# A change to a kernel

A Trainium2 kernel in raw Bass. Each change is traced through the code before it is run; then its result is given, and at the end why.

## The inputs

From the reference program:

~~~python
kernel_name = 'mk_recurrent_d4_jaxref_r8_cec5b2'
~~~

The reference program's inputs, by name, type and shape:

~~~text
L0_attn_x: float32 [4, 512, 128]
L0_attn_gamma: float32 [128]
L0_attn_Wq: float32 [128, 1024]
L0_attn_Wkv: float32 [128, 128]
L0_attn_q_scale: float32 [64]
L0_attn_k_scale: float32 [64]
L0_attn_null_kv: float32 [2, 2, 64]
L0_attn_Wout: float32 [1024, 128]
L0_ffn_Wg: float32 [8, 128]
L0_ffn_bg: float32 [8]
L0_ffn_bias: float32 [8]
L0_ffn_W1: float32 [8, 512, 128]
L0_ffn_b1: float32 [8, 512]
L0_ffn_W2: float32 [8, 128, 512]
L0_ffn_b2: float32 [8, 128]
L0_ffn_Ws1: float32 [512, 128]
L0_ffn_bs1: float32 [512]
L0_ffn_Ws2: float32 [128, 512]
L0_ffn_bs2: float32 [128]
L1_attn_Wq: float32 [16, 128, 64]
L1_attn_Wk: float32 [16, 128, 64]
L1_attn_Wv: float32 [16, 128, 64]
L1_attn_Wo: float32 [16, 64, 128]
L1_attn_bq: float32 [16, 64]
L1_attn_bk: float32 [16, 64]
L1_attn_bv: float32 [16, 64]
L1_attn_bo: float32 [128]
L1_ffn_gate_w: float32 [128, 8]
L1_ffn_gate_b: float32 [8]
L1_ffn_sw1: float32 [1, 128, 256]
L1_ffn_sb1: float32 [1, 256]
L1_ffn_sw2: float32 [1, 128, 128]
L1_ffn_sb2: float32 [1, 128]
L1_ffn_rw1: float32 [8, 128, 256]
L1_ffn_rb1: float32 [8, 256]
L1_ffn_rw2: float32 [8, 128, 128]
L1_ffn_rb2: float32 [8, 128]
L2_attn_ln_g: float32 [128]
L2_attn_ln_b: float32 [128]
L2_attn_m1_Win: float32 [128, 256]
L2_attn_m1_Wconv: float32 [128, 4]
L2_attn_m1_bconv: float32 [128]
L2_attn_m1_Wx: float32 [128, 36]
L2_attn_m1_Wdt: float32 [4, 128]
L2_attn_m1_bdt: float32 [128]
L2_attn_m1_Alog: float32 [128, 16]
L2_attn_m1_Dp: float32 [128]
L2_attn_m1_Wout: float32 [128, 64]
L2_attn_m2_Win: float32 [128, 256]
L2_attn_m2_Wconv: float32 [128, 4]
L2_attn_m2_bconv: float32 [128]
L2_attn_m2_Wx: float32 [128, 36]
L2_attn_m2_Wdt: float32 [4, 128]
L2_attn_m2_bdt: float32 [128]
L2_attn_m2_Alog: float32 [128, 16]
L2_attn_m2_Dp: float32 [128]
L2_attn_m2_Wout: float32 [128, 64]
L2_ffn_Wqkv: float32 [6, 128, 3072]
L2_ffn_q_scale: float32 [6, 64]
L2_ffn_k_scale: float32 [6, 64]
L2_ffn_Wo: float32 [6, 1024, 128]
L2_ffn_ln_g: float32 [6, 128]
L2_ffn_ln_b: float32 [6, 128]
L2_ffn_W1: float32 [6, 128, 682]
L2_ffn_b1: float32 [6, 682]
L2_ffn_W2: float32 [6, 341, 128]
L2_ffn_b2: float32 [6, 128]
L3_attn_qkv_weights: float32 [128, 384]
L3_ffn_gate_w: float32 [128, 8]
L3_ffn_w1: float32 [8, 128, 512]
L3_ffn_w2: float32 [8, 512, 128]
~~~

## The kernel

This version passes the check below. Parts that the changes do not touch are left out, as marked.

~~~python
import numpy as np
import concourse.bass as bass
from concourse import mybir
from contextlib import ExitStack
ALU = mybir.AluOpType
ACT = mybir.ActivationFunctionType
F32 = mybir.dt.float32
BF16 = mybir.dt.bfloat16
U32 = mybir.dt.uint32
AX_X = mybir.AxisListType.X
P = 128
BATCH, SEQ, D = 4, 512, 128
TILES = SEQ // P
NT = BATCH * TILES
HEADS, DH = 16, 64
PAIRS = HEADS // 2
LN_EPS = 1e-5
EXPERTS = 8
CREDIT = 4
# ... lines 20 to 27 left out
    def sb(name, shape, dt=F32):
        return stack.enter_context(nc.sbuf_tensor(f"{tag}_{name}", shape, dt))
# ... lines 30 to 42 left out
        self.eng, self.sem, self.n = eng, semaphore, 0
    def done(self, ins):
        self.n += 1
        ins.then_inc(self.sem, 1)
# ... lines 47 to 55 left out
        sb, sem, _ = scope(nc, stack, "load")
# ... lines 57 to 73 left out
def norm_stage(g, tag):
    nc = g.nc
    with ExitStack() as stack:
        sb, sem, _ = scope(nc, stack, tag)
# ... lines 78 to 85 left out
        turned = sem("turned")
# ... lines 87 to 89 left out
        def _(dve):
# ... lines 91 to 98 left out
            for n in range(NT):
                nc.vector.tensor_scalar(g.xn[:, n], g.x[:, n], mv[:, n, 0:1], rstd[:, n:n + 1],
                                        ALU.subtract, ALU.mult).then_inc(xn_ready, 1)
# ... lines 102 to 106 left out
        def _(pe):
            for b in range(BATCH):
# ... lines 109 to 114 left out
                ins.then_inc(turned, 1)
        @block.scalar
        def _(act):
            for b in range(BATCH):
                act.wait_ge(turned, b + 1)
                nc.scalar.copy(g.xnT[:, b * SEQ:(b + 1) * SEQ], g.ps[:, b % 2]).then_inc(copied, 1)
class Softmax:
    def __init__(self, g, sb, sem, steps, keys, q, k, v, mask, collect, copier):
        self.g, self.nc, self.steps = g, g.nc, steps
        self.keys = keys
        self.q, self.k, self.v = q, k, v
        self.mask = mask
        self.collect = collect
        self.copier = copier
# ... lines 129 to 139 left out
        self.turned = sem("turned")
        self.copied = sem("copied")
        self.pv_done = sem("pv_done")
        self.collected = sem("collected")
# ... lines 144 to 150 left out
    def pe_scores(self, pe, b, n):
        if n >= self.steps:
            return
        nc, nk, mask = self.nc, self.keys(n), self.mask(n)
        s = self.banks(n % 3)
        pe.wait_ge(self.probs_ready, self.at(b, max(n - (1 if nk > 512 else 2), 0)))
        for c0 in range(0, nk, 512):
            c1 = min(c0 + 512, nk)
# ... lines 159 to 166 left out
    def pe_turn(self, pe, b, n):
# ... lines 168 to 170 left out
        for c, c0, rows in self.chunks(n):
# ... lines 172 to 175 left out
        ins.then_inc(self.turned, 1)
    def pe_pv(self, pe, b, n):
# ... lines 178 to 180 left out
        pe.wait_ge(self.collected, self.at(b, n - 1))
        chunks = self.chunks(n)
        for c, c0, rows in chunks:
# ... lines 184 to 204 left out
    def copy_turned(self, eng, copy, b, n):
        eng.wait_ge(self.turned, self.at(b, n + 1))
        eng.wait_ge(self.pv_done, self.at(b, n - 1))
        bank, nk = self.banks(3 + n % 2), self.keys(n)
        full, rows = nk // P * P, nk % P
# ... lines 210 to 225 left out
    def probabilities(self, act, b, n):
        if n < self.steps:
            nk = self.keys(n)
            act.wait_ge(self.negmax_ready, self.at(b, n + 1))
            act.wait_ge(self.turned, self.at(b, max(n - 2, 0)))
# ... lines 231 to 242 left out
    def pool(self, pool, b):
        for n in range(self.steps):
            nk = self.keys(n)
            pool.wait_ge(self.rinv_ready, self.at(b, n + 1))
            self.nc.gpsimd.tensor_tensor(self.p[:, n % 3, 0:nk], self.p[:, n % 3, 0:nk],
                                         self.rinv[:, n:n + 1].broadcast_to([P, nk]), ALU.mult).then_inc(self.scaled, 1)
class PairSoftmax:
    TURN_BANK, TURN_BANKS, PV_BANK = 4, 3, 7
    def __init__(self, g, sb, sem, units, keys, lane, q, k, v, mask_before, mask_after, collect, collector, every, copiers):
        self.g, self.nc, self.units = g, g.nc, units
        self.keys, self.lane = keys, lane
        self.q, self.k, self.v = q, k, v
        self.mask_before, self.mask_after = mask_before, mask_after
        self.collect, self.collector, self.every = collect, collector, every
        self.copiers = copiers
# ... lines 258 to 268 left out
        self.turned = sem("turned")
        self.copied = (sem("copied0"), sem("copied1"))
        self.pv_done = sem("pv_done")
        self.collected = sem("collected")
    def at(self, b, k):
        return CREDIT + b * self.units + k
    def at2(self, b, k):
        return CREDIT + b * 2 * self.units + k
# ... lines 277 to 294 left out
    def pe_scores(self, pe, b, n):
# ... lines 296 to 305 left out
        after = self.mask_after(n) if self.mask_after is not None else None
        m0 = nk - after[2] if after is not None else nk
        for i, (c0, c1) in enumerate(pieces):
# ... lines 309 to 311 left out
        if after is not None:
            spread, mask, width = after
# ... lines 314 to 320 left out
    def pe_turn(self, pe, b, n):
# ... lines 322 to 329 left out
        for h in range(2):
# ... lines 331 to 336 left out
            ins.then_inc(self.turned, 1)
    def pe_pv(self, pe, b, n):
# ... lines 339 to 342 left out
        pe.wait_ge(self.collected, self.at(b, n // self.every * self.every))
# ... lines 344 to 366 left out
    def copy_turned(self, eng, copy, b, n, h):
        if n < 0:
            return
        eng.wait_ge(self.turned, self.at2(b, 2 * n + h + 1))
        eng.wait_ge(self.pv_done, self.at(b, n - 1))
        full = min(self.chunks(n), 4) * P
        ins = copy(self.pT[:, n % 2, h, 0:full], self.g.ps[:, self.turn_bank(n, h), 0:full])
# ... lines 374 to 389 left out
    def probabilities(self, act, b, n):
        if n < self.units:
            act.wait_ge(self.negmax_ready, self.at(b, n + 1))
            act.wait_ge(self.turned, self.at2(b, 2 * max(n - 2, 0)))
# ... lines 394 to 399 left out
    def scalar(self, act, b):
        self.probabilities(act, b, 0)
        self.probabilities(act, b, 1)
        for n in range(self.units + 1):
            self.probabilities(act, b, n + 2)
            if n < self.units:
                for h in range(2):
                    if self.copiers[h] == "act":
                        self.copy_turned(act, self.nc.scalar.copy, b, n, h)
            if n >= 1 and self.collector == "act":
                self.collect(act, b, n - 1)
    def pool(self, pool, b):
        for n in range(self.units):
            nk = self.keys(n)
            pool.wait_ge(self.rinv_ready, self.at(b, n + 1))
            self.nc.gpsimd.tensor_tensor(self.p[:, n % 3, :, 0:nk], self.p[:, n % 3, :, 0:nk],
                                         self.rinv[:, n].unsqueeze(2).broadcast_to([P, 2, nk]),
                                         ALU.mult).then_inc(self.scaled, 1)
PIECE = 256
class OutProduct:
    def __init__(self, g, sb, sem, oT, wo):
        self.g, self.nc, self.oT, self.wo = g, g.nc, oT, wo
        self.s_ready = sem("s_ready")
        self.s_copied = sem("s_copied")
    def tensor(self, pe, b):
        nc, g = self.nc, self.g
        for t in range(TILES):
            pe.wait_ge(self.s_copied, CREDIT + b * TILES + t - 1)
            for c in range(PAIRS):
                ins = nc.tensor.matmul(g.ps[:, t % 2, 0:D], self.oT[:, c, t * P:(t + 1) * P], self.wo[:, c],
                                       start=(c == 0), stop=(c == PAIRS - 1))
            ins.then_inc(self.s_ready, 1)
        pe.wait_ge(self.s_copied, CREDIT + (b + 1) * TILES)
def l0_attn_stage(g):
    nc = g.nc
# ... lines 435 to 441 stand in the diff
        wq = sb("wq", [P, HD])
        wkv = sb("wkv", [P, 2 * DH])
        wo = sb("wo", [P, PAIRS, D])
        gamma = sb("gamma", [P, 1])
        qks = sb("qks", [P, 3])
        null_kv = sb("null_kv", [NULLS, 2 * DH])
# ... lines 448 to 452 left out
        xb = sb("xb", [P, KC * P])
        qb = sb("qb", [P, SEQ])
        kraw = sb("kraw", [P, KC, DH])
# ... lines 456 to 470 stand in the diff
        pre = once("pre")
        zeroed = once("zeroed")
# ... lines 473 to 485 left out
        sq_ready = sem("sq_ready")
        sq_summed = sem("sq_summed")
# ... lines 488 to 511 stand in the diff
            start_counts(sp, sem)
            w = g.w
            for dst, src in ((null_kv[:, 0:DH], w["L0_attn_null_kv"][0]),
                             (null_kv[:, DH:2 * DH], w["L0_attn_null_kv"][1]), (gamma[:], w["L0_attn_gamma"]),
                             (wkv[:], w["L0_attn_Wkv"]), (wq[:], w["L0_attn_Wq"]), (wo[:], w["L0_attn_Wout"])):
                sp.dma_start(dst, src).then_inc(loaded, 16)
# ... lines 518 to 525 stand in the diff
            for n in range(NT):
                ch.done(nc.vector.bn_stats(stats[:, n], g.xn[:, n]))
            ch.join()
            for n in range(NT):
                ch.done(nc.vector.bn_aggr(mv[:, n], stats[:, n]))
            ch.join()
# ... lines 532 to 539 stand in the diff
                nc.vector.tensor_scalar(xg[:, n], g.xn[:, n], mv[:, n, 0:1], rstd[:, n:n + 1],
                                        ALU.subtract, ALU.mult).then_inc(xg_ready, 1)
            assert ch.n == NK_STEPS, ch.n
            with dve.Fori(0, BATCH) as b:
                ch = Chain(dve, dve_step)
                dve.sem_clear(dve_step)
# ... lines 546 to 552 stand in the diff
                ch.done(nc.vector.tensor_reduce(ss[:, 0, 0:KC], ksq[:], AX_X, ALU.add))
                ch.join()
                nc.vector.tensor_scalar(ss[:, 0, 0:KC], ss[:, 0, 0:KC], 1e-24, None, ALU.max).then_inc(ss_ready, 1)
                def sum_squares(t):
                    for i in (2 * t, 2 * t + 1):
                        dve.wait_ge(sq_ready, CREDIT + b * Q + i + 1)
                        nc.vector.tensor_reduce(ss[:, 1 + t, 8 * (i % 2):8 * (i % 2) + 8],
                                                sq[:, i % 2].rearrange("p (h d) -> p h d", d=DH), AX_X,
                                                ALU.add).then_inc(sq_summed, 1)
                    dve.wait_ge(sq_summed, CREDIT + b * Q + 2 * t + 2)
                    nc.vector.tensor_scalar(ss[:, 1 + t], ss[:, 1 + t], 1e-24, None, ALU.max).then_inc(ss_ready, 1)
                def normalize(t):
                    dve.wait_ge(rn_ready, CREDIT + b * (TILES + 1) + t + 2)
                    dve.wait_ge(q_turned, CREDIT + b * Q + 2 * t - 2)
                    for i in (2 * t, 2 * t + 1):
                        hs = slice(8 * (i % 2), 8 * (i % 2) + 8)
                        nc.vector.tensor_tensor(
                            qn[:, t % 2, 512 * (i % 2):512 * (i % 2) + 512].rearrange("p (h d) -> p h d", d=DH),
                            g.ps[:, i % 4].rearrange("p (h d) -> p h d", d=DH),
                            rn[:, 1 + t, hs].unsqueeze(2).broadcast_to([P, 8, DH]), ALU.mult).then_inc(q_normed, 1)
                sum_squares(0)
                dve.wait_ge(rn_ready, CREDIT + b * (TILES + 1) + 1)
                for half in range(2):
                    nc.vector.tensor_tensor(kd[:, :, half], kraw[:],
                                            rn[:, 0, 0:KC].unsqueeze(2).broadcast_to([P, KC, DH]),
                                            ALU.mult).then_inc(kd_ready, 1)
# ... lines 579 to 589 left out
        def _(pool):
            pool.wait_ge(var_ready, 1)
            nc.gpsimd.tensor_tensor(rstd[:], mv[:, :, 1], g.neghalf[:, 0:NT], ALU.pow).then_inc(rstd_ready, 1)
            pool.wait_ge(zeroed, 1)
# ... lines 594 to 604 stand in the diff
                    nc.gpsimd.tensor_tensor(rn[:, j, 0:n], ss[:, j, 0:n], g.neghalf[:, 0:n], ALU.pow).then_inc(rn_ready, 1)
                at.pool(pool, b)
        @block.tensor
        def _(pe):
            pe.wait_ge(loaded, LOADED)
            pe.wait_ge(pre, NK_STEPS)
            for b in range(BATCH):
# ... lines 612 to 614 left out
                for t in range(TILES):
                    ins = nc.tensor.transpose(g.ps[:, b % 2, t * P:(t + 1) * P], xg[:, b * TILES + t], g.ident[:])
# ... lines 617 to 623 left out
            with pe.Fori(0, BATCH) as b:
                pe.wait_ge(xb_ready, CREDIT + 2 * b + 2)
                for t in range(KC):
                    ins = nc.tensor.matmul(at.banks(6)[:, t * P:(t + 1) * P], xb[:, t * P:(t + 1) * P], wkv[:],
                                           start=True, stop=(t > 0))
                    if t == 0:
                        nc.tensor.matmul(g.ps[:, 6, 0:P], g.ident[0:NULLS, :], null_kv[:], start=False, stop=True)
# ... lines 631 to 634 left out
                for t in range(KC):
                    ins = nc.tensor.transpose(at.banks(6)[:, t * P:(t + 1) * P], kd[:, t].rearrange("p a d -> p (a d)"), g.ident[:])
                ins.then_inc(k_turned, 1)
                for t in range(TILES):
                    for half in range(2):
                        i = 2 * t + half
                        pe.wait_ge(q_normed, CREDIT + b * Q + i + 1)
                        pe.wait_ge(q_copied, CREDIT + b * Q + i - 1)
                        for c in range(4):
                            ins = nc.tensor.transpose(g.ps[:, 4 + half, c * P:(c + 1) * P],
                                                      qn[:, t % 2, (4 * half + c) * P:(4 * half + c + 1) * P], g.ident[:])
# ... lines 646 to 651 left out
                pe.wait_ge(at.collected, at.at(b + 1, 0))
                op.tensor(pe, b)
        @block.scalar
        def _(act):
            act.wait_ge(loaded, LOADED)
            act.wait_ge(zeroed, 1)
# ... lines 658 to 661 left out
            with act.Fori(0, BATCH) as b:
                def copy_queries(t):
# ... lines 664 to 671 stand in the diff
                        act.wait_ge(q_ready, CREDIT + b * Q + i + 1)
                        act.wait_ge(sq_summed, CREDIT + b * Q + i - 1)
                        nc.scalar.activation(sq[:, i % 2], g.ps[:, i % 4], ACT.Square).then_inc(sq_ready, 1)
                    if t == 1:
                        act.wait_ge(k_turned, CREDIT + b + 1)
                        nc.scalar.activation(kT[:], at.banks(6)[:, 0:KC * P], ACT.Copy, scale=qks[:, 2:3]).then_inc(kT_ready, 1)
# ... lines 678 to 684 stand in the diff
    nc = g.nc
    HD = HEADS * DH
    QB = 64
    BLOCKS = SEQ // QB
    with ExitStack() as stack:
        sb, once, sem = scope(nc, stack, "l1a")
        wq, wk, wv = (sb(n, [P, HD]) for n in ("wq", "wk", "wv"))
        wo = sb("wo", [P, PAIRS, D])
        bq, bk = (sb(n, [P, PAIRS]) for n in ("bq", "bk"))
# ... lines 694 to 696 left out
        qz = sb("qz", [P, PAIRS, SEQ // QB, 2, QB])
        kT = sb("kT", [P, PAIRS, SEQ])
        v = sb("v", [P, TILES, HD])
        oT = sb("oT", [P, PAIRS, SEQ])
        loaded = once("loaded")
        bq_scaled = once("bq_scaled")
        zeroed = once("zeroed")
# ... lines 704 to 708 left out
        op = OutProduct(g, sb, sem, oT, wo)
        def collect(act, b, n):
            c, i = n // BLOCKS, n % BLOCKS
# ... lines 712 to 714 left out
            for hf in range(2):
                rows = slice(hf * DH, (hf + 1) * DH)
                ins = nc.scalar.copy(oT[rows, c, i * QB:(i + 1) * QB], g.ps[rows, 6 + n % 2, hf * QB:(hf + 1) * QB])
            ins.then_inc(at.collected, 1)
        at = Softmax(g, sb, sem, steps=PAIRS * BLOCKS, keys=lambda n: QB * (n % BLOCKS + 1),
                     q=lambda n: qz[:, n // BLOCKS, n % BLOCKS].rearrange("p h q -> p (h q)"),
                     k=lambda n, c0, c1: kT[:, n // BLOCKS, c0:c1],
                     v=lambda n, c, rows: v[0:rows, c, n // BLOCKS * P:(n // BLOCKS + 1) * P],
                     mask=lambda n: g.causal64[:], collect=collect, copier="dve")
        block = stack.enter_context(nc.Block())
        @block.sync
        def _(sp):
            start_counts(sp, sem)
            for dst, src in ((wq, "L1_attn_Wq"), (wk, "L1_attn_Wk"), (wv, "L1_attn_Wv"), (wo, "L1_attn_Wo"),
                             (bq, "L1_attn_bq"), (bk, "L1_attn_bk")):
                sp.dma_start(dst[:], g.w[src]).then_inc(loaded, 16)
            sp.dma_start(bv[:], g.w["L1_attn_bv"].partition_broadcast(P)).then_inc(loaded, 16)
            sp.dma_start(bo[:], g.w["L1_attn_bo"].partition_broadcast(P)).then_inc(loaded, 16)
        LOADED = 16 * 8
# ... lines 734 to 740 left out
        def _(pe):
            pe.wait_ge(loaded, LOADED)
            with pe.Fori(0, BATCH) as b:
                pe.wait_ge(xb_ready, CREDIT + b + 1)
                for i in range(2 * PAIRS):
                    w, c = (wq, wk)[i % 2], i // 2
                    pe.wait_ge(proj_copied, CREDIT + b * 2 * PAIRS + i - 1)
                    nc.tensor.matmul(g.ps[:, i % 2], w[:, c * P:(c + 1) * P], xb[:],
                                     start=True, stop=True).then_inc(proj_ready, 1)
                for i in range(2 * TILES):
                    t, half = i // 2, i % 2
# ... lines 752 to 754 left out
                pe.wait_ge(proj_copied, CREDIT + (b + 1) * 2 * PAIRS )
                pe.wait_ge(v_copied, CREDIT + (b + 1) * 2 * TILES)
                at.tensor(pe, b)
                pe.wait_ge(at.collected, at.at(b + 1, 0))
                op.tensor(pe, b)
        @block.vector
        def _(dve):
            dve.wait_ge(loaded, LOADED)
            nc.vector.tensor_scalar(bq[:], bq[:], DH ** -0.5, None, ALU.mult).then_inc(bq_scaled, 1)
            nc.vector.memset(at.p[:], 0.0)
            nc.vector.memset(qz[:], 0.0).then_inc(zeroed, 1)
            with dve.Fori(0, BATCH) as b:
                for i in range(2 * TILES):
                    t, half = i // 2, i % 2
                    dve.wait_ge(v_ready, CREDIT + b * 2 * TILES + i + 1)
                    cols = slice(half * 512, half * 512 + 512)
                    nc.vector.tensor_tensor(v[:, t, cols], g.ps[:, 2 + i % 2], bv[:, cols], ALU.add).then_inc(v_copied, 1)
                at.vector(dve, b)
                for t in range(TILES):
                    dve.wait_ge(op.s_ready, CREDIT + b * TILES + t + 1)
                    nc.vector.tensor_tensor(g.s[:, bass.ds(b * TILES + t, 1), :].rearrange("p a d -> p (a d)"),
                                            g.ps[:, t % 2, 0:D], bo[:], ALU.add).then_inc(op.s_copied, 1)
        @block.scalar
        def _(act):
            act.wait_ge(bq_scaled, 1)
            act.wait_ge(zeroed, 1)
            with act.Fori(0, BATCH) as b:
                for i in range(2 * PAIRS):
                    c = i // 2
                    act.wait_ge(proj_ready, CREDIT + b * 2 * PAIRS + i + 1)
# ... lines 785 to 793 left out
STATES, TAPS, DT_RANK, HALF = 16, 4, 4, D // 2
def l2_attn_stage(g):
    nc = g.nc
    PAD = TAPS - 1
    with ExitStack() as stack:
        sb, once, sem = scope(nc, stack, "l2a")
# ... lines 800 to 835 left out
        loaded = once("loaded")
# ... lines 837 to 870 left out
        LOADED = 16 * (2 * len(names) + 2)
# ... lines 872 to 885 left out
        def _(sp):
            start_counts(sp, sem)
            for u in range(2):
                for n in names:
                    dst = wdt[:, u] if n == "Wdt" else par[n.lower()][:, u]
                    sp.dma_start(dst, g.w[f"L2_m{u + 1}_{n}"]).then_inc(loaded, 16)
# ... lines 892 to 894 left out
        def _(pool):
            pool.wait_ge(var_ready, 1)
            nc.gpsimd.tensor_tensor(rstd[:], mv[:, :, 1], g.neghalf[:, 0:NT], ALU.pow).then_inc(rstd_ready, 1)
            def scan(b, u, ahead):
                for n in range(N):
                    pool.wait_ge(hc_ready, at(b, u, N, n + 1))
                    if n == 0:
                        pool.wait_ge(y_ready, at(b, u, 1, 0))
                        nc.gpsimd.tensor_tensor(ysum[:], hc[:, n % 2], zero[:].broadcast_to([P, SEQ]),
                                                ALU.add).then_inc(y_added, 1)
                    else:
                        pool.wait_ge(y_added, at(b, u, N, n))
                        nc.gpsimd.tensor_tensor(ysum[:], ysum[:], hc[:, n % 2], ALU.add).then_inc(y_added, 1)
# ... lines 908 to 911 left out
        def _(pe):
# ... lines 913 to 920 left out
            pe.wait_ge(loaded, LOADED)
# ... lines 922 to 938 left out
            def spread(b, u, n):
# ... lines 940 to 948 left out
            def scan(b, u, ahead):
# ... lines 950 to 959 left out
                for t in range(TILES):
                    c0 = t * D + u * HALF
# ... lines 962 to 971 left out
        def _(dve):
# ... lines 973 to 979 left out
            nc.vector.tensor_scalar(mv[:, :, 1], mv[:, :, 1], LN_EPS, None, ALU.add).then_inc(var_ready, 1)
            ch.done(nc.vector.memset(xp[:], 0.0))
            dve.wait_ge(loaded, LOADED)
# ... lines 983 to 986 left out
            for n in range(NT):
                nc.vector.tensor_scalar(hn[:, n], g.xn[:, n], mv[:, n, 0:1], rstd[:, n:n + 1],
                                        ALU.subtract, ALU.mult).then_inc(hn_ready, 1)
# ... lines 990 to 1108 left out
DEPTH, WINDOW, DI = 6, 32, int(D * 4 * 2 / 3)
def l2_ffn_stage(g):
    nc = g.nc
    HD = HEADS * DH
    QB = 64
    KW = WINDOW + QB
    QBS = P // QB
    QUAD = 4
    QUADS = PAIRS // QUAD
    PER = QBS * QUADS
# ... lines 1119 to 1125 left out
    with ExitStack() as stack:
        sb, once, sem = scope(nc, stack, "l2f")
# ... lines 1128 to 1146 left out
        qz = sb("qz", [P, PAIRS, 2, QBS, 2, QB])
        kT = sb("kT", [P, PAIRS, WINDOW + SEQ])
# ... lines 1149 to 1151 left out
        oT = sb("oT", [P, PAIRS, 2, P])
# ... lines 1153 to 1168 left out
        loaded = once("loaded")
# ... lines 1170 to 1195 left out
        turned = sem("turned")
# ... lines 1197 to 1307 left out
        def _(pe):
# ... lines 1309 to 1314 left out
            def project(it, t, k):
# ... lines 1316 to 1326 left out
                if k < 2:
                    x, rows, c0 = xsT[:, WINDOW + t * P:WINDOW + (t + 1) * P], P, k * HD
                else:
                    w = QBS * t + k - 2
                    x, rows, c0 = xsT[:, w * QB:w * QB + KW], KW, 2 * HD
# ... lines 1332 to 1389 left out
            def mix(it, t):
                if t is None:
                    return
                pe.wait_ge(oT_copied, at(it, 2 * STEPS2, 2 * PER * (t + 1)))
# ... lines 1394 to 1410 left out
            def turn_xn2(it, t):
# ... lines 1412 to 1414 left out
                nc.tensor.transpose(g.ps[:, 7, 0:P], xn2[:], g.ident[:]).then_inc(xn2_turned, 1)
# ... lines 1416 to 1470 left out
        def _(dve):
# ... lines 1472 to 1474 left out
            nc.vector.memset(kT[:], 0.0).then_inc(pad_ready, 1)
# ... lines 1476 to 1480 left out
            def heads(x):
# ... lines 1482 to 1500 left out
            def normalize(it, t, k):
# ... lines 1502 to 1504 left out
                nc.vector.tensor_tensor(heads(nrm[:, k]), heads(banks(2 * k, 2)),
                                        rn[:, k].unsqueeze(2).broadcast_to([P, HEADS, DH]), ALU.mult).then_inc(nrm_ready, 1)
# ... lines 1507 to 1515 left out
            def rotate(ch, it, t, k):
# ... lines 1517 to 1520 left out
                nc.vector.tensor_tensor(cosd[:, k], cosd[:, k], swp[:, k], ALU.add).then_inc(rotated, 1)
            def maxima(it, t, i):
# ... lines 1523 to 1526 left out
                nc.vector.tensor_reduce(negmax[:, QUAD * n:QUAD * (n + 1)],
                                        g.ps[:, 4, 0:QUAD * KW].rearrange("p (c k) -> p c k", k=KW),
                                        AX_X, ALU.max, negate=True).then_inc(negmax_ready, 1)
            def scale(it, t, i):
# ... lines 1531 to 1537 left out
                nc.vector.tensor_tensor(
                    p[:, n % 2], p[:, n % 2],
                    rinv[:, QUAD * n:QUAD * (n + 1)].unsqueeze(2).broadcast_to([P, QUAD, KW]), ALU.mult).then_inc(scaled, 1)
            def copy_probs(it, t, i):
# ... lines 1542 to 1544 left out
                dve.wait_ge(turned, at(it, STEPS2, n + 1))
                dve.wait_ge(pv_done, at(it, STEPS2, n - 1))
                nc.vector.tensor_copy(pT[:, n % 2].rearrange("p c q -> p (c q)"), g.ps[0:KW, 5]).then_inc(pT_copied, 1)
            def moments_of(ch, it, t):
# ... lines 1549 to 1557 left out
                nc.vector.tensor_scalar(mv[:, 1:2], mv[:, 1:2], LN_EPS, None, ALU.add).then_inc(moments, 1)
            def normalize_shifted(it, t):
# ... lines 1560 to 1562 left out
                nc.vector.tensor_scalar(xn2[:, 0:D // 2], yb[:, t, 0:D // 2], mv[:, 0:1], rstd[:],
                                        ALU.subtract, ALU.mult).then_inc(xn2_ready, 1)
                nc.vector.tensor_scalar(xn2[:, D // 2:D], g.ps[:, 7, 0:D // 2], mv[:, 0:1], rstd[:],
                                        ALU.subtract, ALU.mult).then_inc(xn2_ready, 1)
            def bias_hidden(it, t, hf):
                if t is None:
                    return
                dve.wait_ge(hid_ready, at(it, 2 * TILES, 2 * t + 2 - hf))
                nc.vector.tensor_tensor((ha, hg)[hf][:], g.ps[:, 7, 0:DI],
                                        b1[:, bass.ds(weight_slot(it), 1), hf * DI:(hf + 1) * DI].rearrange("p a c -> p (a c)"),
                                        ALU.add).then_inc((ha_ready, hg_ready)[hf], 1)
            def gate_hidden(it, t):
# ... lines 1575 to 1578 left out
                nc.vector.tensor_tensor(hh[:], ha[:], hg[:], ALU.mult).then_inc(hh_ready, 1)
            def feed_out(it, t):
# ... lines 1581 to 1583 left out
                nc.vector.tensor_tensor(yt[:], g.ps[:, 7, 0:D], yb[:, t], ALU.add).then_inc(yt_ready, 1)
                dve.wait_ge(yt_ready, at(it, TILES, t + 1))
                nc.vector.tensor_tensor(g.gate[:, bass.ds((it & (BATCH - 1)) * TILES + t, 1), :].rearrange("p a d -> p (a d)"),
                                        yt[:], b2[:, bass.ds(weight_slot(it), 1), :].rearrange("p a d -> p (a d)"),
                                        ALU.add).then_inc(y_ready, 1)
            def mix_out(it, t):
# ... lines 1590 to 1592 left out
                nc.vector.tensor_tensor(yb[:, t], yb[:, t], g.ps[:, 6, 0:D], ALU.add).then_inc(y_mixed, 1)
# ... lines 1594 to 1627 left out
        def _(act):
            act.wait_ge(pad_ready, 1)
            def shift_copies(it, t):
                if t is not None:
                    act.wait_ge(y_turned, at(it, TILES, t + 1))
                    c0 = WINDOW + t * P
                    nc.scalar.copy(xsT[0:64, c0:c0 + P], g.ps[0:64, 7, 0:P]).then_inc(xs_ready, 1)
                    nc.scalar.copy(xsT[64:P, c0 + 1:c0 + P + 1], g.ps[64:P, 7, 0:P]).then_inc(xs_ready, 1)
# ... lines 1636 to 1639 left out
            def copy_values(it, t, j):
                if t is not None:
                    act.wait_ge(projected, at(it, 4 * TILES, 4 * t + j + 3))
                    nc.scalar.copy(vw[:, (QBS * t + j) % (2 * QBS)], banks(2 * j, 2)[0:KW]).then_inc(v_copied, 1)
# ... lines 1644 to 1652 left out
            def copy_k(it, t):
                if t is not None:
                    act.wait_ge(qk_turned, at(it, 2 * TILES, 2 * t + 2))
                    nc.scalar.copy(kT[:, :, WINDOW + t * P:WINDOW + (t + 1) * P],
                                   banks(2, 2).rearrange("p (c q) -> p c q", c=PAIRS)).then_inc(k_copied, 1)
            def exps(ch, it, t, i):
# ... lines 1659 to 1662 left out
                act.wait_ge(turned, at(it, STEPS2, n - 1))
# ... lines 1664 to 1670 left out
            def copy_outputs(it, t, i):
# ... lines 1672 to 1676 left out
                for hf in range(2):
                    rows = slice(hf * DH, (hf + 1) * DH)
                    nc.scalar.copy(oT[rows, quad * QUAD:(quad + 1) * QUAD, t % 2, j * QB:(j + 1) * QB],
                                   g.ps[rows, 6].rearrange("p (c h q) -> p c h q", h=2, q=QB)[:, :, hf]).then_inc(oT_copied, 1)
# ... lines 1681 to 1690 left out
            def copy_hidden(it, t):
                if t is not None:
                    act.wait_ge(hh_turned, at(it, TILES, t + 1))
                    nc.scalar.copy(hT[:, 0:2], g.ps[:, 7, 0:2 * P].rearrange("p (c n) -> p c n", c=2)).then_inc(hT_ready, 1)
                    nc.scalar.copy(hT[0:CH[2][1], 2], g.ps[0:CH[2][1], 7, 2 * P:3 * P]).then_inc(hT_ready, 1)
# ... lines 1696 to 1716 left out
            act.wait_ge(y_ready, CREDIT + DEPTH * BATCH * TILES)
            nc.scalar.activation(g.gate[:], g.gate[:], ACT.Silu).then_inc(y_final, 1)
# ... lines 1719 to 1741 stand in the diff
        zeroed = once("zeroed")
        kF_product = once("kF_product")
# ... lines 1744 to 1746 left out
        xb_ready = sem("xb_ready")
        kT_ready = sem("kT_ready")
# ... lines 1749 to 1773 stand in the diff
        def _(sp):
            start_counts(sp, sem)
# ... lines 1776 to 1782 stand in the diff
            sp.wait_ge(kd_stored, 16 * BATCH)
            for b in range(BATCH):
                for h in range(HEADS):
                    sp.dma_start(kT_all[h * W:(h + 1) * W, b].rearrange("c (d m) -> c d m", d=W),
                                 kd[b, h * W:(h + 1) * W].rearrange("d c m -> c d m")).then_inc(kT_loaded, 16)
        @block.gpsimd
# ... lines 1789 to 1799 stand in the diff
            pe.wait_ge(kF_ready, BATCH)
            with pe.Fori(0, BATCH) as b:
                pe.wait_ge(xb_ready, CREDIT + b + 1)
                nc.tensor.matmul(g.ps[:, 4], wq[:], xb[:], start=True, stop=True).then_inc(q_ready, 1)
                for t in range(TILES):
                    ins = nc.tensor.matmul(g.ps[:, 6, t * P:(t + 1) * P], xb[:, t * P:(t + 1) * P], wv[:],
# ... lines 1806 to 1811 left out
                pe.wait_ge(summed, CREDIT + (b + 1) * GROUPS)
                for t in range(TILES):
                    ins = nc.tensor.transpose(g.ps[:, 5, t * P:(t + 1) * P], oT[:, t * P:(t + 1) * P], g.ident[:])
                ins.then_inc(o_turned, 1)
                pe.wait_ge(o_stored, CREDIT + b + 1)
        @block.vector
        def _(dve):
            for b in range(BATCH):
                dve.wait_ge(kF_product, b + 1)
# ... lines 1821 to 1827 stand in the diff
                dve.wait_ge(v_ready, CREDIT + b + 1)
                nc.vector.tensor_copy(v[:].rearrange("p t d -> p (t d)"), g.ps[:, 6]).then_inc(v_copied, 1)
                dve.wait_ge(q_copied, CREDIT + b + 1)
                for t in range(TILES):
# ... lines 1832 to 1839 stand in the diff
                nc.vector.tensor_copy(g.s[:, bass.ds(b * TILES, TILES), :].rearrange("p t d -> p (t d)"),
# ... lines 1841 to 1850 stand in the diff
        self.g, self.tag = g, tag
        self.E, self.HC, self.swiglu, self.biased, self.routing = experts, chunks, swiglu, biased, routing
        self.run()
    def run(self):
        g, nc = self.g, self.g.nc
        E, HC, swiglu, biased, routing = self.E, self.HC, self.swiglu, self.biased, self.routing
        HIN = 2 if swiglu else HC
# ... lines 1858 to 1861 left out
        with ExitStack() as stack:
# ... lines 1863 to 1902 left out
            PER = HIN if not swiglu else 1
# ... lines 1904 to 1907 left out
            def _(sp):
                start_counts(sp, sem)
                for dst, src in loads[2:] + loads[:2]:
                    sp.dma_start(dst[:], src).then_inc(loaded, 16)
# ... lines 1912 to 1925 left out
            def outputs(pe, b, e):
                pe.wait_ge(h_ready, CREDIT + b * NH + (e + 1) * PER)
# ... lines 1928 to 1958 left out
            def route(dve, b):
# ... lines 1960 to 1970 left out
                if routing == "sigmoid":
                    nc.vector.tensor_tensor(z[:], z[:], bg[:, 1].unsqueeze(1).broadcast_to([P, TILES, R]),
                                            ALU.add).then_inc(z_ready, 1)
# ... lines 1974 to 2011 left out
                nc.vector.tensor_tensor(rw[:, :, 0:R], pick[:, 0], pick[:, 1], ALU.add).then_inc(rw_ready, 1)
# ... lines 2013 to 2028 left out
            def _(dve):
                dve.wait_ge(loaded, 16 * len(loads))
                with dve.Fori(0, BATCH) as b:
# ... lines 2032 to 2038 left out
                    for e in range(E):
                        if swiglu:
# ... lines 2041 to 2043 left out
                            nc.vector.scalar_tensor_tensor(h[:, e % 2, 0], g.ps[:, (2 * e + 1) % 4],
                                                           b1[:, 2 * e + 1:2 * e + 2], sa[:, e % 2],
                                                           ALU.add, ALU.mult).then_inc(h_ready, 1)
# ... lines 2047 to 2121 left out
def rotary_constants():
    f = np.float32
    half = np.arange(0, DH, 2, dtype=f)
# ... lines 2125 to 2139 left out
def finish_stage(g, gate_tensor, last):
# ... lines 2141 to 2143 left out
    with ExitStack() as stack:
        sb, sem, _ = scope(nc, stack, tag)
# ... lines 2146 to 2150 left out
        def _(dve):
            nc.vector.tensor_tensor(g.s[:], g.s[:], gate_tensor[:], ALU.mult).then_inc(prod_done, 1)
            dve.wait_ge(prod_done, 1)
            nc.vector.tensor_tensor(g.x[:], g.x[:], g.s[:], ALU.add).then_inc(x_ready, 1)
# ... lines 2155 to 2160 left out
def four_gated_layers(nc, x_in, weights, consts, out):
    g = Ctx()
    g.nc, g.x_in, g.w, g.c, g.out, g.serial = nc, x_in, weights, consts, out, 0
    with ExitStack() as stack:
        def sb(name, shape, dt=F32):
            return stack.enter_context(nc.sbuf_tensor(name, shape, dt))
# ... lines 2167 to 2171 left out
        g.ident = sb("ident", [P, P])
        g.identb = sb("identb", [P, P], BF16)
        g.causal64 = sb("causal64", [P, 64], BF16)
        g.causal8 = sb("causal8", [P, 8], BF16)
        g.neghalf = sb("neghalf", [P, 64])
        g.ps = stack.enter_context(nc.psum_tensor("ps", [P, 8, 512], F32))
# ... lines 2178 to 2184 left out
        finish_stage(g, g.gate, k == 3)
def constants():
# ... lines 2187 to 2197 stand in the diff
        return w.reshape(-1, P, w.shape[-1]).transpose(1, 0, 2)
    def cols(v):
        return v.reshape(-1, P).T
    HD = HEADS * DH
# ... lines 2202 to 2211 left out
def kernel(**inputs):
# ... lines 2213 to 2216 left out
    def dram(name, a):
        a = np.ascontiguousarray(a)
        arrays[name] = a
        return nc.dram_tensor(name, a.shape, mybir.dt.from_np(a.dtype), kind="ExternalInput").ap()
    x = dram("x_dram", inputs["L0_attn_x"])
    weights = {n: dram(f"{n}_dram", a) for n, a in layouts({k: np.asarray(v) for k, v in inputs.items()}).items()}
    consts = {n: dram(f"{n}_const", a) for n, a in constants().items()}
    out = nc.dram_tensor("out_dram", (BATCH, SEQ, D), F32, kind="ExternalOutput").ap()
    four_gated_layers(nc, x, weights, consts, out)
    r = _run(nc, [arrays], core_ids=[0])
    return r.results[0]["out_dram"]
~~~

## The check

Each version is built for the chip and then run in the instruction-level simulator with its race detector on. The run must end, and the outputs must be finite and agree with the reference within bounds. A version can fail by a data race, a semaphore race, a deadlock, NaN or inf, wrong values, a read of memory that it has not written, or a refusal by the build. The simulator fills memory that was never written with NaN and refuses most reads of bytes that still belong to an earlier tile.

## Change 1, to the kernel above

~~~diff
--- before.py
+++ after.py
@@ -435,7 +435,7 @@
     HD = HEADS * DH
     SCALE = 8.0
     NULLS, PREFIX = 2, 64
-    QB = P // PAIRS
+    QB = P // HEADS
     KC = TILES + 1
     with ExitStack() as stack:
         sb, once, sem = scope(nc, stack, "l0a")
@@ -456,15 +456,12 @@
         ksq = sb("ksq", [P, KC, DH])
         kd = sb("kd", [P, KC, 2, DH])
         kT = sb("kT", [P, KC * P])
-        v = sb("v", [P, KC, DH])
+        v = sb("v", [P, KC, 2, DH])
         sq = sb("sq", [P, 2, 512])
         qn = sb("qn", [P, 2, HD])
         ss = sb("ss", [P, TILES + 1, HEADS])
         rn = sb("rn", [P, TILES + 1, HEADS])
-        qT = sb("qT", [P, SEQ // QB, PAIRS, QB])
-        spread = sb("spread", [P, P], BF16)
-        later = sb("later", [P, QB], BF16)
-        consts = sb("consts", [P, P + QB])
+        qz = sb("qz", [P, SEQ // QB, HEADS, QB])
         oT = sb("oT", [P, PAIRS, SEQ])
         loaded = once("loaded")
         dve_step = once("dve_step")
@@ -488,24 +485,23 @@
         q_normed = sem("q_normed")
         q_turned = sem("q_turned")
         q_copied = sem("q_copied")
-        p_zeroed = sem("p_zeroed")
         op = OutProduct(g, sb, sem, oT, wo)
         def collect(act, b, n):
             if n == 0:
                 act.wait_ge(op.s_ready, CREDIT + b * TILES)
             act.wait_ge(at.pv_done, at.at(b, n + 1))
-            nc.scalar.copy(oT[:, :, n * QB:(n + 1) * QB],
-                           g.ps[:, at.PV_BANK, 0:P].rearrange("p (c q) -> p c q", q=QB)).then_inc(at.collected, 1)
-        def lane(n, h):
-            return slice(h * DH, (h + 1) * DH)
+            for hf in range(2):
+                rows = slice(hf * DH, (hf + 1) * DH)
+                ins = nc.scalar.copy(oT[rows, :, n * QB:(n + 1) * QB],
+                                     g.ps[rows, 6 + n % 2, 0:P].rearrange("p (c h q) -> p c h q", h=2, q=QB)[:, :, hf])
+            ins.then_inc(at.collected, 1)
         free = PREFIX // QB
-        at = PairSoftmax(g, sb, sem, units=SEQ // QB, keys=lambda n: NULLS + max(QB * (n + 1), PREFIX), lane=lane,
-                         q=lambda n, h: qT[lane(n, h), n].rearrange("p c q -> p (c q)"),
-                         k=lambda n, h, c0, c1: kT[lane(n, h), c0:c1], v=lambda n, h, c: v[:, c],
-                         mask_before=None, mask_after=lambda n: None if n < free else (spread, later, QB),
-                         collect=collect, collector="act", every=1, copiers=("dve", "dve"))
+        at = Softmax(g, sb, sem, steps=SEQ // QB, keys=lambda n: NULLS + max(QB * (n + 1), PREFIX),
+                     q=lambda n: qz[:, n].rearrange("p h q -> p (h q)"), k=lambda n, c0, c1: kT[:, c0:c1],
+                     v=lambda n, c, rows: v[0:rows, c].rearrange("p a d -> p (a d)"),
+                     mask=lambda n: None if n < free else g.causal8[:], collect=collect, copier="dve")
         block = stack.enter_context(nc.Block())
-        LOADED = 16 * 12
+        LOADED = 16 * 10
         Q = 2 * TILES
         @block.sync
         def _(sp):
@@ -518,8 +514,6 @@
             for i, n in enumerate(("L0_attn_q_scale", "L0_attn_k_scale")):
                 for half in range(2):
                     sp.dma_start(qks[half * DH:half * DH + DH, i:i + 1], w[n]).then_inc(loaded, 16)
-            sp.dma_start(consts[:, 0:P], g.c["spread16"]).then_inc(loaded, 16)
-            sp.dma_start(consts[:, P:P + QB], g.c["later16"]).then_inc(loaded, 16)
         @block.vector
         def _(dve):
             ch = Chain(dve, pre)
@@ -532,8 +526,8 @@
             nc.vector.tensor_scalar(mv[:, :, 1], mv[:, :, 1], LN_EPS, None, ALU.add).then_inc(var_ready, 1)
             dve.wait_ge(loaded, LOADED)
             ch.done(nc.vector.tensor_scalar(qks[:, 2:3], qks[:, 0:1], qks[:, 1:2], SCALE, ALU.mult, ALU.mult))
-            nc.vector.tensor_copy(spread[:], consts[:, 0:P])
-            nc.vector.tensor_copy(later[:], consts[:, P:P + QB])
+            nc.vector.memset(at.p[:], 0.0)
+            nc.vector.memset(qz[:], 0.0)
             nc.vector.memset(xb[:], 0.0).then_inc(zeroed, 1)
             dve.wait_ge(rstd_ready, 1)
             for n in range(NT):
@@ -546,7 +540,8 @@
                 dve.wait_ge(kv_ready, CREDIT + b + 1)
                 kv = at.banks(6)[:, 0:KC * P].rearrange("p (t c) -> p t c", t=KC)
                 ch.done(nc.vector.tensor_copy(kraw[:], kv[:, :, 0:DH]))
-                ch.done(nc.vector.tensor_copy(v[:], kv[:, :, DH:2 * DH]))
+                for half in range(2):
+                    ch.done(nc.vector.tensor_copy(v[:, :, half], kv[:, :, DH:2 * DH]))
                 ch.join()
                 ch.done(nc.vector.tensor_tensor(ksq[:], kraw[:], kraw[:], ALU.mult))
                 ch.join()
@@ -594,11 +589,9 @@
             pool.wait_ge(xgT_ready, BATCH)
             with pool.Fori(0, BATCH) as b:
                 pool.wait_ge(q_ready, CREDIT + b * Q)
-                pool.wait_ge(at.turned, at.at2(b, 0))
                 nc.gpsimd.tensor_copy(xb[:, NULLS:NULLS + SEQ], g.xnT[:, bass.ds(b * SEQ, SEQ)]).then_inc(xb_ready, 1)
                 nc.gpsimd.tensor_copy(qb[:], xgT[:].rearrange("p t d -> p (t d)")[:, bass.ds(b * SEQ, SEQ)])\
                     .then_inc(xb_ready, 1)
-                nc.gpsimd.memset(at.p[:], 0.0).then_inc(p_zeroed, 1)
                 for j in range(TILES + 1):
                     n = KC if j == 0 else HEADS
                     pool.wait_ge(ss_ready, CREDIT + b * (TILES + 1) + j + 1)
@@ -664,8 +657,10 @@
                     for half in range(2):
                         act.wait_ge(q_turned, CREDIT + b * Q + 2 * t + half + 1)
                         steps = slice(t * P // QB, (t + 1) * P // QB)
-                        ins = nc.scalar.copy(qT[:, steps, 4 * half:4 * half + 4].rearrange("p i c q -> p c i q"),
-                                             g.ps[:, 4 + half].rearrange("p (c i q) -> p c i q", c=4, q=QB))
+                        for hf in range(2):
+                            rows = slice(hf * DH, (hf + 1) * DH)
+                            dst = qz[rows, steps, 8 * half:8 * half + 8].rearrange("p i (c h) q -> p h c i q", h=2)[:, hf]
+                            ins = nc.scalar.copy(dst, g.ps[rows, 4 + half].rearrange("p (c i q) -> p c i q", c=4, q=QB))
                         ins.then_inc(q_copied, 1)
                 for t in range(TILES):
                     for i in (2 * t, 2 * t + 1):
@@ -678,7 +673,6 @@
                     if t >= 1:
                         copy_queries(t - 1)
                 copy_queries(TILES - 1)
-                act.wait_ge(p_zeroed, CREDIT + b + 1)
                 at.scalar(act, b)
 NK_STEPS = 2 * NT + 1
 def l1_attn_stage(g):
@@ -1719,23 +1713,29 @@
 def l3_attn_stage(g):
     nc = g.nc
     W = D // HEADS
-    QB = P // HEADS
-    GROUP = 8
+    LANES = 4
+    PER = HEADS // LANES
+    QB = P // PER
+    BLOCKS = SEQ // QB
+    GROUP = 4
     M = SEQ // W
     with ExitStack() as stack:
         sb, once, sem = scope(nc, stack, "l3a")
         wq = sb("wq", [P, D])
-        heads = sb("heads", [P, HEADS])
+        consts = sb("consts", [P, PER + P + QB])
+        heads = consts[:, 0:PER]
+        spread = sb("spread", [P, P], BF16)
+        later = sb("later", [P, QB], BF16)
         wk = sb("wk", [P, D])
         wv = sb("wv", [P, D])
         kF = sb("kF", [P, BATCH, W, M])
         kT_all = sb("kT_all", [P, BATCH, SEQ])
         xb = sb("xb", [P, SEQ])
         qT = sb("qT", [P, SEQ])
-        qz = sb("qz", [P, SEQ // QB, HEADS, QB])
+        qz = sb("qz", [P, BLOCKS, PER, QB])
         kT = sb("kT", [P, SEQ])
         v = sb("v", [P, TILES, D])
-        own = sb("own", [P, 2, GROUP, HEADS, QB])
+        own = sb("own", [P, 2, GROUP, PER, QB])
         oT = sb("oT", [P, SEQ])
         kd = nc.dram_tensor("k_turn", (BATCH, P, W, M), F32).ap()
         loaded = once("loaded")
@@ -1749,25 +1749,38 @@
         q_ready = sem("q_ready")
         q_copied = sem("q_copied")
         qz_ready = sem("qz_ready")
+        p_zeroed = sem("p_zeroed")
+        owned = sem("owned")
         summed = sem("summed")
         o_turned = sem("o_turned")
         v_ready = sem("v_ready")
         v_copied = sem("v_copied")
         o_stored = sem("o_stored")
-        GROUPS = SEQ // QB // GROUP
+        GROUPS = BLOCKS // GROUP
         def collect(dve, b, n):
-            i, j = n // GROUP, n % GROUP
+            if n % 2 == 0:
+                return
+            i = n // 2
             dve.wait_ge(at.pv_done, at.at(b, n + 1))
-            nc.vector.tensor_tensor(own[:, i % 2, j], g.ps[:, 6 + n % 2, 0:P].rearrange("p (h q) -> p h q", q=QB),
-                                    heads[:].unsqueeze(2).broadcast_to([P, HEADS, QB]), ALU.mult).then_inc(at.collected, 1)
-            if j == GROUP - 1:
+            if i % GROUP == 0:
+                dve.wait_ge(summed, CREDIT + b * GROUPS + i // GROUP - 1)
+            nc.vector.tensor_tensor(own[:, i // GROUP % 2, i % GROUP],
+                                    g.ps[:, at.PV_BANK, 0:P].rearrange("p (h q) -> p h q", q=QB),
+                                    heads.unsqueeze(2).broadcast_to([P, PER, QB]), ALU.mult).then_inc(at.collected, 2)
+            if i % GROUP == GROUP - 1:
                 dve.wait_ge(at.collected, at.at(b, n + 1))
-                dve.wait_ge(o_turned, CREDIT + b)
-                nc.vector.tensor_reduce(oT[:, i * GROUP * QB:(i + 1) * GROUP * QB].rearrange("p (j q) -> p j q", q=QB),
-                                        own[:, i % 2].rearrange("p j h q -> p j q h"), AX_X, ALU.add).then_inc(summed, 1)
-        at = Softmax(g, sb, sem, steps=SEQ // QB, keys=lambda n: QB * (n + 1),
-                     q=lambda n: qz[:, n].rearrange("p h q -> p (h q)"), k=lambda n, c0, c1: kT[:, c0:c1],
-                     v=lambda n, c, rows: v[0:rows, c], mask=lambda n: g.causal8[:], collect=collect, copier="act")
+                if i == GROUP - 1:
+                    dve.wait_ge(o_turned, CREDIT + b)
+                nc.vector.tensor_reduce(oT[:, (i - GROUP + 1) * QB:(i + 1) * QB].rearrange("p (j q) -> p j q", q=QB),
+                                        own[:, i // GROUP % 2].rearrange("p j h q -> p j q h"), AX_X,
+                                        ALU.add).then_inc(summed, 1)
+        def lane(n, h):
+            return slice((2 * (n % 2) + h) * QB, (2 * (n % 2) + h + 1) * QB)
+        at = PairSoftmax(g, sb, sem, units=2 * BLOCKS, keys=lambda n: QB * (n // 2 + 1), lane=lane,
+                         q=lambda n, h: qz[lane(n, h), n // 2].rearrange("p h q -> p (h q)"),
+                         k=lambda n, h, c0, c1: kT[lane(n, h), c0:c1], v=lambda n, h, c: v[:, c, lane(n, h)],
+                         mask_before=None, mask_after=lambda n: (spread, later, QB),
+                         collect=collect, collector="dve", every=2, copiers=("dve", "act"))
         block = stack.enter_context(nc.Block())
         w = g.w["L3_attn_qkv_weights"]
         @block.sync
@@ -1776,7 +1789,7 @@
             sp.dma_start(wk[:], w[:, D:2 * D]).then_inc(loaded, 16)
             sp.dma_start(wv[:], w[:, 2 * D:3 * D]).then_inc(loaded, 16)
             sp.dma_start(wq[:], w[:, 0:D]).then_inc(loaded, 16)
-            sp.dma_start(heads[:], g.c["heads"]).then_inc(loaded, 16)
+            sp.dma_start(consts[:], g.c["fours"]).then_inc(loaded, 16)
             for b in range(BATCH):
                 sp.wait_ge(kF_ready, b + 1)
                 sp.dma_start(kd[b], kF[:, b]).then_inc(kd_stored, 16)
@@ -1789,11 +1802,14 @@
         def _(pool):
             with pool.Fori(0, BATCH) as b:
                 pool.wait_ge(v_ready, CREDIT + b)
+                pool.wait_ge(at.turned, at.at2(b, 0))
                 nc.gpsimd.tensor_copy(xb[:], g.xnT[:, bass.ds(b * SEQ, SEQ)]).then_inc(xb_ready, 1)
+                nc.gpsimd.memset(at.p[:], 0.0).then_inc(p_zeroed, 1)
                 at.pool(pool, b)
         @block.tensor
         def _(pe):
             pe.wait_ge(loaded, 16 * 4)
+            pe.wait_ge(zeroed, 1)
             for b in range(BATCH):
                 nc.tensor.matmul(g.ps[:, b], wk[:], g.xnT[:, b * SEQ:(b + 1) * SEQ],
                                  start=True, stop=True).then_inc(kF_product, 1)
@@ -1821,7 +1837,8 @@
                 nc.vector.tensor_copy(kF[:, b], g.ps[:, b].rearrange("p (m c) -> p c m", c=W)).then_inc(kF_ready, 1)
             dve.wait_ge(kT_loaded, 16 * BATCH * HEADS)
             dve.wait_ge(loaded, 16 * 4)
-            nc.vector.memset(at.p[:], 0.0).then_inc(zeroed, 1)
+            nc.vector.tensor_copy(spread[:], consts[:, PER:PER + P])
+            nc.vector.tensor_copy(later[:], consts[:, PER + P:]).then_inc(zeroed, 1)
             with dve.Fori(0, BATCH) as b:
                 dve.wait_ge(at.scores_ready, at.at(b, 0))
                 nc.vector.tensor_copy(kT[:], kT_all[:, bass.ds(b, 1)].rearrange("p a n -> p (a n)")).then_inc(kT_ready, 1)
@@ -1832,8 +1849,8 @@
                     steps = slice(t * P // QB, (t + 1) * P // QB)
                     nc.vector.tensor_tensor(qz[:, steps],
                                             qT[:, t * P:(t + 1) * P].rearrange("p (i q) -> p i q", q=QB)
-                                            .unsqueeze(2).broadcast_to([P, P // QB, HEADS, QB]),
-                                            heads[:].unsqueeze(1).unsqueeze(3).broadcast_to([P, P // QB, HEADS, QB]),
+                                            .unsqueeze(2).broadcast_to([P, P // QB, PER, QB]),
+                                            heads.unsqueeze(1).unsqueeze(3).broadcast_to([P, P // QB, PER, QB]),
                                             ALU.mult).then_inc(qz_ready, 1)
                 at.vector(dve, b)
                 dve.wait_ge(o_turned, CREDIT + b + 1)
@@ -1841,10 +1858,10 @@
                                       g.ps[:, 5]).then_inc(o_stored, 1)
         @block.scalar
         def _(act):
-            act.wait_ge(zeroed, 1)
             with act.Fori(0, BATCH) as b:
                 act.wait_ge(q_ready, CREDIT + b + 1)
                 nc.scalar.activation(qT[:], g.ps[:, 4], ACT.Copy, scale=W ** -0.5).then_inc(q_copied, 1)
+                act.wait_ge(p_zeroed, CREDIT + b + 1)
                 at.scalar(act, b)
 class Mixture:
     def __init__(self, nc, g, tag, experts, chunks, swiglu, biased, routing):
@@ -2187,11 +2204,9 @@
     i = np.arange(P)
     def causal(n):
         return np.where(np.arange(n)[None] > i[:, None] % n, np.float32(-1e30), np.float32(0))
-    near = np.arange(16)[None]
-    spread16 = (i[:, None] % 64 == i[None] % 16).astype(np.float32)
-    later16 = np.where((near > i[:, None] % 64) & (i[:, None] % 64 < 16), np.float32(-1e30), np.float32(0))
-    heads = (i[:, None] // (D // HEADS) == np.arange(HEADS)[None]).astype(np.float32)
-    return {"ident": np.eye(P, dtype=np.float32), "causal64": causal(64), "causal8": causal(8), "spread16": spread16, "later16": later16, "heads": heads,
+    fours = np.concatenate([(i[:, None] // 8 % 4 == np.arange(4)[None]), (i[:, None] % 32 == i[None] % 32),
+                            np.where(np.arange(32)[None] > i[:, None] % 32, np.float32(-1e30), np.float32(0))], 1)
+    return {"ident": np.eye(P, dtype=np.float32), "causal64": causal(64), "causal8": causal(8), "fours": fours.astype(np.float32),
             **more_constants()}
 def layouts(a):
     def rows(w):
~~~

### Trace

1. The diff, hunk by hunk.
 - l0 sizes: QB goes from 16 to 8. `v` becomes [P, 5, 2, 64]. `qz` [P, 64, 16, 8] replaces `qT`; spread, later and consts go.
 - l0 `at`: PairSoftmax becomes Softmax with 64 steps. `collect` reads bank 6 + n % 2. `p_zeroed` goes and LOADED becomes 16 * 10.
 - l0 sync: two loads are dropped. l0 vector: memsets of `at.p` and `qz`, and two `v` copies instead of one.
 - l0 pool: the `at.turned` wait and the memset of `at.p` go. l0 scalar: copies into `qz`, and the `p_zeroed` wait goes.
 - l3 sizes: QB 32, PER 4, BLOCKS 16, GROUP 4, with a `consts` tile plus spread and later. New semaphores are `p_zeroed` and `owned`.
 - l3 `at`: PairSoftmax with 32 units, `every=2`, PV bank 7. `collect` increments by 2.
 - l3 sync loads `fours`. l3 pool gains an `at.turned` wait and a memset. l3 tensor gains `pe.wait_ge(zeroed, 1)`.
 - l3 vector: `zeroed` now comes from the `later` copy. l3 scalar: the `zeroed` wait becomes a `p_zeroed` wait. `constants()` gives `fours` in place of spread16, later16 and heads.

2. l0 loads. The tuple loop gives 6 transfers (two null_kv, gamma, wkv, wq, wo) and the qks loop gives 4, so 10 in all. `LOADED = 16 * 10` agrees.

3. l0 `qz` layout. For t = 0, steps are 0:16; for t = 3, 48:64. Source bank 4 + half viewed as (c i q) is 4 x 16 x 8 = 512 columns. Transposed column block 4*half + c holds heads 2(4*half + c) + hf on rows hf*64 onward. The destination `(c h)` with `[:, hf]` picks head 8*half + 2c + hf, the same head. The other half of the rows stays at the memset's zero, so contracting all 128 rows against the duplicated kT gives one head's scores.

4. l0 `collect`. PV columns are head*8 + q, viewed (c h q) = 8 x 2 x 8. Rows hf take odd or even heads into `oT[rows, :, n*8:(n+1)*8]`. Both `v` halves are the same data, so either row half is right. It gives one increment per step, 64 per batch, which meets `at.at(b + 1, 0)` if Softmax's `at` counts steps; that method is left out.

5. l0 keys and banks. Is there an overlap at 514 keys? Only n = 63 has nk = 514. Scores start at slot 0 and run into bank 1, and `n - (1 if nk > 512 else 2)` tightens the wait. The turned data uses banks(4), so banks 4 and 5, below PV bank 7. The treatment of `mask(n)` being None for n < 8 lies in lines 159 to 166, which are left out.

6. l0 chain. One more `ch.done` lies inside the loop, after its own `sem_clear`. The assert covers only the prologue: 16 + 16 + 1 = 33 = 2*NT + 1. It still holds.

7. l0 removed waits. `p_zeroed` had one setter and one waiter, and both go. The new memsets precede `memset(xb[:]).then_inc(zeroed, 1)` on the strict FIFO Vector queue, and both pool and scalar wait on `zeroed`.

8. l3 collection counts. n = 1 gives i = 0 and collected +2; PE at n = 2 waits `at(b, 2)`. At n = 7, i = 3: the wait is `at(b, 8)` after four increments of 2, so it is met. `own` slot 0 is reused at i = 8, behind summed CREDIT + 4b + 1, after group 0's reduce. The last trip, n = 31, gives i = 15 and summed reaches 4(b + 1), which PE waits for before the output transposes. No count is short here.

9. l3 shapes. `heads.unsqueeze(2)` broadcasts to [P, 4, 32] = 128 columns. `qz[:, steps]` for t = 3 is blocks 12:16, four blocks of 4 x 32. `fours` has 4 + 128 + 32 = 164 columns, the width of `consts`. Lanes start at partitions 0, 32, 64 and 96, legal tile positions.

10. l3 `p` zeroing. Pool waits `at.turned` at `at2(b, 0)` = CREDIT + 64b, all turns of the earlier batch, then memsets. Scalar waits `p_zeroed` CREDIT + b + 1 before `at.scalar`. Batch 0 passes through the credit. `owned` is declared and never used in the printed lines, which harms nothing.

11. l3 `spread` and `later`. PE reads them for the mask, so a wait is needed. The added one is at the head of the tensor block:
 `pe.wait_ge(loaded, 16 * 4)`
 `pe.wait_ge(zeroed, 1)`
 `for b in range(BATCH): nc.tensor.matmul(g.ps[:, b], wk[:], ...).then_inc(kF_product, 1)`.
 Who raises `zeroed`, and after what? The vector block reads, in order:
 `for b in range(BATCH): dve.wait_ge(kF_product, b + 1)`, then the kF copy with `then_inc(kF_ready, 1)`;
 `dve.wait_ge(kT_loaded, 16 * BATCH * HEADS)`;
 `dve.wait_ge(loaded, 16 * 4)`;
 the spread copy; the later copy with `then_inc(zeroed, 1)`.

12. By hand. PE passes `loaded` at 64 and stops at zeroed >= 1 with zeroed = 0. No product is issued, so kF_product = 0. DVE at b = 0 stops at kF_product >= 1. Sync stops at `sp.wait_ge(kF_ready, b + 1)` with kF_ready = 0, so the turned K never loads. Pool issues batch 0's `xb` copy and memset and then needs `rinv_ready`. Scalar waits for `q_ready`.

13. Could a starting credit break the ring? `zeroed` and `kF_product` are both made with `once(...)`, not `sem(...)`. `start_counts(sp, sem)` is given only `sem`, and the waits on these two carry no CREDIT term (`b + 1` and `1`). The printed diff shows a single increment of `zeroed` in this stage, the one behind the kF waits. In the old code only scalar waited on `zeroed`, so PE was free to issue the products. The ring PE -> zeroed -> DVE -> kF_product -> PE has no outside entry.

14. Weighing. The l0 move closes wherever its lines are printed, and the l3 arithmetic agrees. The wait moved onto PE closes a cycle on every schedule: PE needs `zeroed`, whose only setter stands behind four products PE has not issued. The run should reach l3 attention and stop there. The left-out mask and allocation lines of the Softmax classes are lesser, unproven risks. The forecast is a deadlock.

Verdict before the run: it deadlocks (chance of passing: 3 in 100).

### Result

The version deadlocked.

~~~text
DeadlockException: Deadlock detected!
simulate(): machine quiescent with 27 timeline(s) still parked — deadlock:
  core 0 I-14582: parked on SemWait { wait: SyncWait { sync_type: semaphore, id: 103, ant_name: Some("l3a_kF_ready"), wait_mode: sem_ge_imm, wait_value: Some(1), wait_reg: None }, receive_overhead_ns: 0 }
  core 0 I-14684: parked on SemWait { wait: SyncWait { sync_type: semaphore, id: 121, ant_name: Some("l3a_rinv_ready"), wait_mode: sem_ge_reg, wait_value: None, wait_reg: Some("Pool_tmp_14681") }, receive_overhead_ns: 35 }
  core 0 I-14815: parked on SemWait { wait: SyncWait { sync_type: semaphore, id: 101, ant_name: Some("l3a_zeroed"), wait_mode: sem_ge_imm, wait_value: Some(1), wait_reg: None }, receive_overhead_ns: 29 }
  core 0 I-15610: parked on SemWait { wait: SyncWait { sync_type: semaphore, id: 102, ant_name: Some("l3a_kF_product"), wait_mode: sem_ge_imm, wait_value: Some(1), wait_reg: None }, receive_overhead_ns: 7 }
[cut]
~~~

## Trying a fix

Step 12's ring is confirmed. The printed part of the cut message shows `l3a_zeroed` and `l3a_kF_product` parked at 1, `l3a_kF_ready` behind them. PE must issue its four products before waiting for `zeroed`; after `kF_ready`, the wait still stands before any mask matmul.

~~~diff
--- before.py
+++ after.py
@@ -1810,9 +1810,9 @@
         def _(pe):
             pe.wait_ge(loaded, 16 * 4)
-            pe.wait_ge(zeroed, 1)
             for b in range(BATCH):
                 nc.tensor.matmul(g.ps[:, b], wk[:], g.xnT[:, b * SEQ:(b + 1) * SEQ],
                                  start=True, stop=True).then_inc(kF_product, 1)
             pe.wait_ge(kF_ready, BATCH)
+            pe.wait_ge(zeroed, 1)
             with pe.Fori(0, BATCH) as b:
                 pe.wait_ge(xb_ready, CREDIT + b + 1)
~~~

The products need only `loaded` and `g.xnT`, so `kF_product` reaches 4, Vector stores kF, sync loads `kT_all`, and the `later` copy raises `zeroed` without PE. PE still waits before its first mask matmul. No count or allocation changes. The remaining risk is a second fault in the 32-unit PairSoftmax that the deadlock hid: bank reuse between PV bank 7, turn banks and the projections, or wrong values. The printed counts agree, so a pass is likely. Chance of passing: 87 in 100.

The patched version passed the check.

The pass confirms that the moved wait removes the ring and that no second fault lay behind it in the check; the patched version was not run on a chip. It cures the fault and keeps the whole change. It orders a little more than the mask needs: batch 0's `wq` and `wv` products wait behind `zeroed`, and so behind `kT_loaded`, though they do not read the mask operands.

## Why change 1 failed

The rule comes from the code: a wait may not stand before work that its only setter needs, unless a starting credit or an earlier increment lets it pass. Before the change only Scalar waited on `zeroed` in the printed lines of this stage, so PE's `wk` products stood behind no such wait. A chip would hang too; the Trainium skill's page on debugging hangs names unsatisfiable semaphore waits as a cause (not run on a chip).

The trace in hindsight. The verdict before the run was right. Steps 11 to 13 decided it: step 11 places the setter, step 12 walks the stop by hand, and step 13 rules out a starting credit. The recounts hold: 6 + 4 = 10 loads, 16 + 16 + 1 = 33 chain steps, 4 + 128 + 32 = 164 columns, and 4 x 2 = 8 at n = 7.

Step 4 rests on the left-out `at` method of Softmax, and step 5 leaves `mask(n)` being None to left-out lines. The deadlock itself does not settle the l3 mask and lane arithmetic. The patched version keeps all of those lines and passed, so the check found no fault there.

To carry over. When a wait is added or moved, find its only setter and list every wait before that setter; if one of them needs work that the new wait now holds back, and neither a starting credit nor an earlier increment lets a wait of that ring pass, the kernel deadlocks.
